# A change to a kernel

A Trainium2 kernel in Tile. Each change is traced through the code before it is run; then its result is given, and at the end why.

## The inputs

From the reference program:

~~~python
kernel_name = 'mk_cond_resid_d2_seqx_r2_c85c95'
~~~

The reference program's inputs, by name, type and shape:

~~~text
x: float32 [8, 512, 512]
cond_1024: float32 [8, 512]
L0_cond_base_layer: float32 [512, 512]
L0_cond_w1: float32 [512, 512]
L0_cond_b1: float32 [512]
L0_cond_w2: float32 [512, 8192]
L0_cond_b2: float32 [8192]
L0_cond_ln_g: float32 [512]
L0_cond_ln_b: float32 [512]
L1_cond_router_W: float32 [1024, 8]
L1_cond_router_bias: float32 [8]
L1_cond_w1: float32 [512, 1024]
L1_cond_w3: float32 [512, 1024]
L1_cond_w2: float32 [1024, 512]
L1_cond_W1e: float32 [8, 512, 512]
L1_cond_W2e: float32 [8, 512, 512]
~~~

## The kernel

This version passes the check below.

~~~python
from contextlib import ExitStack
import concourse.bass as bass
import concourse.tile as tile
from concourse import mybir
from concourse.masks import make_identity
from concourse._compat import with_exitstack
F32 = mybir.dt.float32
F16 = mybir.dt.float16
I32 = mybir.dt.int32
U32 = mybir.dt.uint32
AF = mybir.ActivationFunctionType
ALU = mybir.AluOpType
AX = mybir.AxisListType
P = 128
D = 512
NB = 8
NT = 32
NE = 8
HS = 1024
RANK = 8
NSLOT = 71
PRE = (0, 5, 3, 4, 1)
POST = (2, 6, 7)
LN_EPS = 1e-5
SX = 16.0
SBASE = 16.0
SXA = 64.0
SH = 64.0
SW = 1024.0
SZ = 4.0
SG = 0.25
PASSES = ((0, 0), (0, 1), (1, 0))
@with_exitstack
def cond_resid_kernel(
    ctx: ExitStack,
    tc: tile.TileContext,
    x: bass.AP,
    cond: bass.AP,
    base_layer: bass.AP,
    c_w1: bass.AP,
    c_b1: bass.AP,
    c_w2: bass.AP,
    c_b2: bass.AP,
    ln_g: bass.AP,
    ln_b: bass.AP,
    router_W: bass.AP,
    router_bias: bass.AP,
    s_w1: bass.AP,
    s_w3: bass.AP,
    s_w2: bass.AP,
    W1e: bass.AP,
    W2e: bass.AP,
    out: bass.AP,
):
    nc = tc.nc
    PSUM = bass.MemoryType.PSUM
    xf = x.flatten_outer_dims()
    cst = ctx.enter_context(tc.tile_pool(name="cst", bufs=1, side="left"))
    big = ctx.enter_context(tc.tile_pool(name="big", bufs=1, side="left"))
    dram = ctx.enter_context(tc.tile_pool(name="dram", bufs=1, space=bass.MemoryType.DRAM))
    ps = ctx.enter_context(tc.tile_pool(name="ps", bufs=1, space=PSUM))
    x2d = dram.tile([NT * P, 2 * D], F16, name="x2d")
    bd = dram.tile([NB * 4 * P, D], F32, name="bd")
    yd = dram.tile([NSLOT * P, D], F32, name="yd")
    def bank(tag, bufs, name, shape=(P, 512), dtype=F32):
        return ps.tile(list(shape), dtype, tag=tag, bufs=bufs, name=name)
    def split(hi, lo, src, scale):
        nc.scalar.activation(hi, src, AF.Copy, scale=scale)
        nc.vector.scalar_tensor_tensor(lo, src, scale, hi, op0=ALU.mult, op1=ALU.subtract)
    identF = cst.tile([P, P], F32, name="identF")
    make_identity(nc, identF)
    identH = cst.tile([P, P], F16, name="identH")
    nc.vector.tensor_copy(identH, identF)
    iotaF = cst.tile([P, P], F32, name="iotaF")
    iotaH = cst.tile([P, P], F16, name="iotaH")
    tokF = cst.tile([P, NT], F32, name="tokF")
    ones = cst.tile([P, P], F16, name="ones")
    nc.vector.memset(ones, 1.0)
    tri = cst.tile([P, P], F16, name="tri")
    nc.gpsimd.affine_select(
        out=tri, in_=ones, compare_op=ALU.is_gt, fill=0.0, base=0, pattern=[[1, P]], channel_multiplier=-1
    )
    bias8 = cst.tile([P, NE], F32, name="bias8")
    s_all = cst.tile([P, NT, NE], F32, name="s_all")
    idf = cst.tile([P, NT, 2], F32, name="idf")
    r16 = cst.tile([P, 4, 16], F16, name="r16")
    tb = cst.tile([P, NB, NE], F32, name="tb")
    sl = cst.tile([P, 2, NT], U32, name="sl")
    gate = cst.tile([P, 2, NT], F32, name="gate")
    ids = cst.tile([P, NSLOT], U32, name="ids")
    eidx = cst.tile([1, NSLOT], I32, name="eidx")
    xt = big.tile([P, NB, 4, 2, 4, P], F16, name="xt")
    ws1 = big.tile([P, 2, 4, HS], F16, name="ws1")
    ws3 = big.tile([P, 2, 4, HS], F16, name="ws3")
    ws2 = big.tile([P, 2, 8, D], F16, name="ws2")
    wk = ctx.enter_context(tc.tile_pool(name="wk", bufs=1, side="left", reuse_waits="tile"))
    w2e = xt.rearrange("p e t h c m -> p e (t h c m)").rearrange("p e (h c o) -> p e h c o", h=2, c=4)
    w2st = ws1.rearrange("p a c n -> p (a c n)").bitcast(F32).rearrange("p (n w) -> p n w", n=4)
    w2hl = ws3.rearrange("p a c n -> p (a c n)").rearrange("p (n h w) -> p n h w", n=4, h=2)
    ws2v = ws2.rearrange("p a f o -> p (a f o)")
    xbp = ws2v[:, 0 : NB * 4 * 96].rearrange("p (b c m) -> p b c m", b=NB, c=4)
    y0a = ws2v[:, 4096:8192].bitcast(F32).rearrange("p (t o) -> p t o", t=4)
    def transposed(dst, src):
        nc.sync.dma_start_transpose(dst, src)
    def stile(tag, bufs, name, shape=(P, D), dtype=F32):
        return wk.tile(list(shape), dtype, tag=tag, bufs=bufs, name=name)
    def shared_blocks(blocks):
        prev = None
        def second(lo, hi):
            b, f, a, py, _ = prev
            for t in range(lo, hi):
                for i, (ha, hw) in enumerate(PASSES):
                    nc.tensor.matmul(
                        py[t],
                        a[:, ha, t * P : (t + 1) * P],
                        ws2[:, hw, f, :],
                        start=(f == 0 and i == 0),
                        stop=(f == 7 and i == 2),
                    )
        def finished():
            b, f, _, py, finish = prev
            if f == 7:
                for t in range(4):
                    finish(b, t, py[t])
        py = None
        for b, xsrc, finish in blocks:
            for f in range(8):
                pp = []
                for i, w in enumerate((ws1, ws3)):
                    pp.append(bank(("p1", "p3")[i], 1, f"pp{b}_{f}_{i}"))
                    n = 0
                    for c in range(4):
                        for hw, hx in PASSES:
                            nc.tensor.matmul(
                                pp[i],
                                w[:, hw, c, f * P : (f + 1) * P],
                                xsrc[:, :, hx, c, :],
                                start=(n == 0),
                                stop=(n == 11),
                            )
                            n += 1
                    yield b, f, i
                s = stile("s", 2, f"s{b}_{f}")
                nc.scalar.activation(s, pp[0], AF.Silu, scale=1.0 / SW)
                mark["dve"] = nc.vector.tensor_tensor(s, pp[1], s, op=ALU.mult)
                a = stile("aT", 2, f"a{b}_{f}", (P, 2, D), F16)
                split(a[:, 0, :], a[:, 1, :], s, SG / SW)
                if prev is not None:
                    second(0, 2)
                    yield b, f, 2
                    second(2, 4)
                    finished()
                    yield b, f, 3
                if f == 0:
                    py = [bank("py", 4, f"py{b}_{t}") for t in range(4)]
                prev = (b, f, a, py, finish)
        yield None
        second(0, 4)
        finished()
    mark = {}
    KS = 1.0 / (SG * SW * 3.0)
    def finish_pre(b, t, py):
        r0 = b * 512 + t * P
        xh = stile("fx", 2, f"fxh{b}_{t}", (P, 2, D), F16)
        nc.sync.dma_start(xh.rearrange("p h c -> p (h c)"), x2d[r0 : r0 + P, :])
        acc = stile("fx", 2, f"facc{b}_{t}")
        nc.vector.scalar_tensor_tensor(acc, py, KS, xh[:, 0, :], op0=ALU.mult, op1=ALU.add)
        nc.vector.tensor_tensor(acc, acc, xh[:, 1, :], op=ALU.add)
        nc.sync.dma_start(bd[r0 : r0 + P, :], acc)
    with ExitStack() as c12:
        p12 = c12.enter_context(tc.tile_pool(name="p12", bufs=1, side="right", reuse_waits="tile"))
        y0r = p12.tile([P, 2, 4, D], F32, name="y0r")
        def y0_of(b, t):
            if b == 0:
                return y0a[:, t, :]
            if b < 3:
                return y0r[:, b - 1, t, :]
            v = xt[:, b + 3].rearrange("p t h c m -> p (t h c m)").bitcast(F32)
            return v[:, t * D : (t + 1) * D]
        iotaI = p12.tile([P, P], I32, tag="sz", bufs=4, name="iotaI")
        nc.gpsimd.iota(iotaI, pattern=[[1, P]], base=0, channel_multiplier=0)
        nc.vector.tensor_copy(iotaF, iotaI)
        nc.vector.tensor_copy(iotaH, iotaI)
        tokI = p12.tile([P, NT], I32, tag="sz", bufs=4, name="tokI")
        nc.gpsimd.iota(tokI, pattern=[[P, NT]], base=-2048, channel_multiplier=1)
        nc.vector.tensor_copy(tokF, tokI)
        cond_sb = p12.tile([NB, D], F32, tag="x2", bufs=2, name="cond_sb")
        nc.sync.dma_start(cond_sb, cond)
        gb = p12.tile([NB, 2, D], F32, tag="stg", bufs=3, name="gb")
        nc.sync.dma_start(gb[:, 0, :], ln_g[None, :].to_broadcast([NB, D]))
        nc.sync.dma_start(gb[:, 1, :], ln_b[None, :].to_broadcast([NB, D]))
        b1sb = p12.tile([P, 4], F32, name="b1sb")
        rwsb = p12.tile([P, 8, NE], F32, name="rwsb")
        b2sb = p12.tile([P, 2, 4, RANK], F32, name="b2sb")
        bw = p12.tile([P, 2, 4, D], F16, name="bw")
        def base_weights(h):
            st = w2st[:, h, :].rearrange("p (c o) -> p c o", c=2)
            nc.sync.dma_start(
                st, base_layer[h * 256 : (h + 1) * 256, :].rearrange("(c p) o -> p c o", p=P)
            )
            for i in range(2):
                c = 2 * h + i
                d = st[:, i, c * P : (c + 1) * P]
                nc.vector.scalar_tensor_tensor(d, identF, 2.0, d, op0=ALU.mult, op1=ALU.add)
                split(bw[:, 0, c, :], bw[:, 1, c, :], st[:, i, :], SBASE)
        def x_load(b, h):
            xs = p12.tile([P, 2, D], F32, tag="stg", bufs=3, name=f"xs{b}_{h}")
            r0 = b * 512 + h * 256
            nc.sync.dma_start(xs, xf[r0 : r0 + 256, :].rearrange("(t p) c -> p t c", p=P))
            return xs
        def x_turn(b, h, xs):
            for i in range(2):
                t = 2 * h + i
                pt = bank(("tr", "rs")[t % 2], 1, f"xp{b}_{t}", (P, 4, P))
                for c in range(4):
                    nc.tensor.transpose(pt[:, c, :], xs[:, i, c * P : (c + 1) * P], identF)
                split(xt[:, b, t, 0], xt[:, b, t, 1], pt, SX)
        def x_block(b):
            for h in range(2):
                x_turn(b, h, x_load(b, h))
        def base_mm(po, b, t, stop):
            n = 0
            for c in range(4):
                for hx, hb in PASSES:
                    nc.tensor.matmul(
                        po,
                        xt[:, b, t, hx, c, :],
                        bw[:, hb, c, :],
                        start=(n == 0),
                        stop=(stop and n == 11),
                    )
                    n += 1
        def base_block(b):
            for t in range(4):
                po = bank(("p1", "p3")[t % 2], 1, f"pb{b}_{t}")
                base_mm(po, b, t, True)
                nc.scalar.activation(y0_of(b, t), po, AF.Copy, scale=1.0 / (SX * SBASE))
        xs0 = x_load(0, 0)
        base_weights(0)
        xs1 = x_load(0, 1)
        base_weights(1)
        with nc.allow_non_contiguous_dma(reason="small vectors"):
            nc.sync.dma_start(b1sb, c_b1.rearrange("(c p) -> p c", p=P))
        x_turn(0, 0, xs0)
        x_turn(0, 1, xs1)
        stats = p12.tile([NB, 6], F32, name="stats")
        nc.vector.bn_stats(stats, cond_sb)
        mv = p12.tile([NB, 2], F32, name="mv")
        nc.vector.bn_aggr(mv, stats)
        ve = p12.tile([NB, 1], F32, name="ve")
        nc.vector.tensor_scalar_add(ve, mv[:, 1:2], LN_EPS)
        rec = p12.tile([NB, 1], F32, name="rec")
        nc.vector.reciprocal(rec, ve)
        rs0 = p12.tile([NB, 1], F32, name="rs0")
        nc.scalar.activation(rs0, rec, AF.Sqrt)
        tn = p12.tile([NB, 1], F32, name="tn")
        nc.vector.tensor_mul(tn, rs0, rs0)
        nc.vector.tensor_mul(tn, tn, ve)
        nc.vector.tensor_scalar(tn, tn, -0.5, 1.5, op0=ALU.mult, op1=ALU.add)
        rs = p12.tile([NB, 1], F32, name="rs")
        nc.vector.tensor_mul(rs, rs0, tn)
        ae = p12.tile([NB, D], F32, tag="x2", bufs=2, name="ae")
        nc.vector.tensor_scalar(ae, cond_sb, mv[:, 0:1], rs, op0=ALU.subtract, op1=ALU.mult)
        nc.vector.tensor_mul(ae, ae, gb[:, 0, :])
        nc.vector.tensor_add(ae, ae, gb[:, 1, :])
        cT = p12.tile([P, 2, 4, NB], F32, name="cT")
        pct = bank("py", 4, "pct", (P, 2, 4, NB))
        for i, src in enumerate((ae, cond_sb)):
            for c in range(4):
                nc.tensor.transpose(pct[:, i, c, :], src[:, c * P : (c + 1) * P], identF[:NB, :NB])
        nc.vector.tensor_copy(cT, pct)
        pht = bank("py", 4, "pht", (P, 4, NB))
        for h in range(2):
            st = p12.tile([P, 4, 256], F32, tag="stg", bufs=3, name=f"w1st{h}")
            nc.sync.dma_start(
                st, c_w1[:, h * 256 : (h + 1) * 256].rearrange("(c p) j -> p c j", p=P)
            )
            for i in range(2):
                for c in range(4):
                    nc.tensor.matmul(
                        pht[:, 2 * h + i, :],
                        st[:, c, i * P : (i + 1) * P],
                        cT[:, 0, c, :],
                        start=(c == 0),
                        stop=(c == 3),
                    )
        hF = p12.tile([P, 4, NB], F32, name="hF")
        for j in range(4):
            nc.scalar.activation(hF[:, j, :], pht[:, j, :], AF.Gelu, bias=b1sb[:, j : j + 1])
        h16 = p12.tile([P, 4, 16], F16, name="h16")
        split(h16[:, :, 0:8], h16[:, :, 8:16], hF, SH)
        with nc.allow_non_contiguous_dma(reason="small vectors"):
            nc.sync.dma_start(rwsb, router_W.rearrange("(c p) e -> p c e", p=P))
            nc.sync.dma_start(b2sb, c_b2.rearrange("(a c p r) -> p a c r", a=2, p=P, r=RANK))
        nc.sync.dma_start(bias8, router_bias[None, :].to_broadcast([P, NE]))
        split(r16[:, :, 0:8], r16[:, :, 8:16], rwsb[:, 0:4, :], SW)
        ptl = bank("py", 4, "ptl", (NB, NE))
        for c in range(4):
            nc.tensor.matmul(
                ptl, cT[:, 1, c, :], rwsb[:, 4 + c, :], start=(c == 0), stop=(c == 3)
            )
        tl = p12.tile([NB, NE], F32, name="tl")
        nc.vector.tensor_copy(tl, ptl)
        tld = p12.tile([NB, NB, NE], F32, name="tld")
        nc.vector.tensor_tensor(
            tld,
            tl[:, None, :].to_broadcast([NB, NB, NE]),
            identF[:NB, :NB, None].to_broadcast([NB, NB, NE]),
            op=ALU.mult,
        )
        ones8 = p12.tile([NB, P], F32, name="ones8")
        nc.vector.memset(ones8, 1.0)
        ptb = bank("py", 4, "ptb", (P, NB, NE))
        nc.tensor.matmul(ptb, ones8, tld, start=True, stop=True)
        nc.vector.tensor_copy(tb, ptb)
        pxw = [bank("py", 4, f"pxw{a}", (P, 4, RANK, 16)) for a in range(2)]
        xab = [p12.tile([P, 4 * RANK, NB], F32, tag="sz", bufs=4, name=f"xab{a}") for a in range(2)]
        xap = p12.tile([P, NB, 4, 96], F16, name="xap")
        nc.gpsimd.memset(xap.rearrange("p b c m -> p (b c m)").bitcast(F32), 0.0)
        nc.gpsimd.memset(xbp.rearrange("p b c m -> p (b c m)").bitcast(F32), 0.0)
        xbt = p12.tile([96, NB, D], F16, name="xbt")
        def w2_piece(n):
            a, ch, kc = n // 16, (n // 4) % 4, n % 4
            st, wh = w2st[:, n % 4, :], w2hl[:, n % 4]
            c0 = a * 4096 + ch * 1024
            nc.sync.dma_start(st, c_w2[kc * P : (kc + 1) * P, c0 : c0 + 1024])
            split(wh[:, 0, :], wh[:, 1, :], st, SW)
            for r in range(RANK):
                for hw in range(2):
                    nc.tensor.matmul(
                        pxw[a][:, ch, r, :],
                        wh[:, hw, :].rearrange("p (d r) -> p r d", r=RANK)[:, r, :],
                        h16[:, kc, :],
                        start=(ch == 0 and kc == 0 and r == 0 and hw == 0),
                        stop=(ch == 3 and kc == 3 and r == RANK - 1 and hw == 1),
                        skip_group_check=True,
                    )
        def w2_end(a):
            xr = p12.tile([P, 4 * RANK, NB], F32, tag="x2", bufs=2, name=f"xr{a}")
            nc.vector.tensor_reduce(
                xr, pxw[a].rearrange("p c r (h b) -> p (c r) b h", h=2), AX.X, ALU.add
            )
            nc.vector.scalar_tensor_tensor(
                xab[a],
                xr,
                1.0 / (SH * SW),
                b2sb[:, a].rearrange("p c r -> p (c r)")[:, :, None].to_broadcast([P, 4 * RANK, NB]),
                op0=ALU.mult,
                op1=ALU.add,
            )
            v = xab[a].rearrange("p (c r) b -> p b c r", c=4)
            dst = (xap, xbp)[a]
            hi = dst[:, :, :, 0:8]
            nc.scalar.activation(hi, v, AF.Copy, scale=SXA)
            lo = dst[:, :, :, 8:16] if a == 0 else dst[:, :, :, 64:72]
            for c in range(4):
                nc.vector.scalar_tensor_tensor(
                    lo[:, :, c], v[:, :, c], SXA, hi[:, :, c], op0=ALU.mult, op1=ALU.subtract
                )
            if a == 0:
                for g in (32, 64):
                    nc.vector.tensor_copy(dst[:, :, :, g : g + 16], dst[:, :, :, 0:16])
            else:
                for g in (8, 32, 40):
                    nc.vector.tensor_copy(dst[:, :, :, g : g + 8], hi)
                nc.vector.tensor_copy(dst[:, :, :, 72:80], lo)
                for b in range(NB):
                    pt = bank(("tr", "rs")[b % 2], 1, f"xbtp{b}", (96, 4, P), F16)
                    for c in range(4):
                        nc.tensor.transpose(pt[:, c, :], xbp[:, b, c, :], identH)
                    nc.vector.tensor_copy(xbt[:, b, :], pt.rearrange("p c o -> p (c o)"))
        for b in range(5):
            x_block(b + 1)
            for n in range(8 * b - 1 if b else 0, 8 * b + 7):
                if n < 32:
                    w2_piece(n)
                    if n == 15:
                        w2_end(0)
                    if n == 31:
                        w2_end(1)
            base_block(b)
        szs = {}
        def lowrank_z(b, tag):
            pz = bank(tag, 4 if tag == "py" else 1, f"pz{b}", (96, 512))
            n = 0
            for c in range(4):
                for hx in range(2):
                    nc.tensor.matmul(pz, xap[:, b, c, :], xt[:, b, :, hx, c, :], start=(n == 0), stop=(n == 7))
                    n += 1
            szs[b] = sz = p12.tile([96, 512], F16, tag="sz", bufs=4, name=f"sz{b}")
            k = SZ / (SX * SXA)
            nc.scalar.activation(sz, pz, AF.Copy, scale=k)
            nc.vector.scalar_tensor_tensor(
                sz[32:64, :], pz[32:64, :], k, sz[32:64, :], op0=ALU.mult, op1=ALU.subtract
            )
        def x2_tile(b, t, fused, tag="tr", po=None):
            if po is None:
                po = bank(tag, 1, f"pl{b}_{t}")
                if fused:
                    base_mm(po, b, t, False)
            nc.tensor.matmul(po, szs[b][:, t * P : (t + 1) * P], xbt[:, b, :], start=not fused, stop=True)
            xh = p12.tile([P, 2, D], F16, tag="x2h", bufs=3, name=f"x2h{b}_{t}")
            if fused:
                split(xh[:, 0, :], xh[:, 1, :], po, 1.0 / (SX * SBASE))
            else:
                x2 = p12.tile([P, D], F32, tag="x2", bufs=2, name=f"x2_{b}_{t}")
                nc.vector.scalar_tensor_tensor(
                    x2, po, 1.0 / (SZ * SXA), y0_of(b, t), op0=ALU.mult, op1=ALU.add
                )
                split(xh[:, 0, :], xh[:, 1, :], x2, 1.0)
            r0 = b * 512 + t * P
            xh = xh.rearrange("p h c -> p (h c)")
            transposed(xt[:, b, t].rearrange("p h c m -> p (h c) m"), xh)
            nc.sync.dma_start(x2d[r0 : r0 + P, :], xh)
        def scores(b, t):
            for c in range(4):
                for hx in range(2):
                    nc.tensor.matmul(
                        prt[:, b, t, :],
                        xt[:, b, t, hx, c, :],
                        r16[:, c, :],
                        start=(c == 0 and hx == 0),
                        stop=(c == 3 and hx == 1),
                    )
            if t == 3:
                lg = s_all[:, 4 * b : 4 * b + 4, :]
                nc.vector.tensor_reduce(
                    lg, prt[:, b].rearrange("p t (h e) -> p t e h", h=2), AX.X, ALU.add
                )
                nc.vector.scalar_tensor_tensor(
                    lg,
                    lg,
                    1.0 / SW,
                    tb[:, b : b + 1, :].to_broadcast([P, 4, NE]),
                    op0=ALU.mult,
                    op1=ALU.add,
                )
        def x_late(b, t):
            xs = p12.tile([P, D], F32, tag="stg", bufs=3, name=f"xs{b}_{t}")
            r0 = b * 512 + t * P
            nc.sync.dma_start(xs, xf[r0 : r0 + P, :])
            xh = p12.tile([P, 2, D], F16, tag="x2h", bufs=3, name=f"xh{b}_{t}")
            split(xh[:, 0, :], xh[:, 1, :], xs, SX)
            transposed(
                xt[:, b, t].rearrange("p h c m -> p (h c) m"), xh.rearrange("p h c -> p (h c)")
            )
        def load_shared(n):
            st = p12.tile([P, 1024], F32, tag="stg", bufs=3, name=f"wst{n}")
            if n < 8:
                w, dst, c = (s_w1, ws1, n) if n < 4 else (s_w3, ws3, n - 4)
                nc.sync.dma_start(st, w[c * P : (c + 1) * P, :])
                split(dst[:, 0, c, :], dst[:, 1, c, :], st, SW)
            else:
                f = 2 * (n - 8)
                sv = st.rearrange("p (f o) -> p f o", f=2)
                nc.sync.dma_start(
                    sv, s_w2[f * P : (f + 2) * P, :].rearrange("(f p) o -> p f o", p=P)
                )
                split(ws2[:, 0, f : f + 2, :], ws2[:, 1, f : f + 2, :], sv, SW)
        for n in range(8):
            load_shared(n)
        ctx.enter_context(tc.manual_schedule(engines={mybir.EngineType.PE}))
        pls = [bank("py", 4, f"pl5_{t}") for t in range(2)]
        lowrank_z(0, "tr")
        for t in range(2):
            base_mm(pls[t], 5, t, False)
        lowrank_z(5, "rs")
        for t in range(4):
            x2_tile(0, t, False, ("tr", "rs", "p1", "p3")[t])
        for n in range(8, 12):
            load_shared(n)
        pls += [bank("py", 4, f"pl5_{t}") for t in range(2, 4)]
        for t in range(2, 4):
            base_mm(pls[t], 5, t, False)
        for t in range(4):
            x2_tile(5, t, True, po=pls[t])
        prt = bank("rs", 1, "prt", (P, NB, 4, 16))
        for t in range(4):
            scores(0, t)
        steps = []
        for b, fused in ((3, False), (4, False), (1, False), (2, False), (6, True), (7, True)):
            steps.append((lowrank_z, b, "tr"))
            steps += [(x2_tile, b, t, fused) for t in range(4)]
        late = [(x_late, b, t) for b in (6, 7) for t in range(4)]
        waiting = [(5, t) for t in range(4)]
        flow = shared_blocks([(b, xt[:, b], finish_pre) for b in PRE])
        fresh = []
        while steps or waiting:
            b, f, place = next(flow)
            if place == 0:
                for w in waiting:
                    scores(*w)
                waiting, fresh = fresh, []
            if steps:
                step, *args = steps.pop(0)
                step(*args)
                if step is x2_tile:
                    fresh.append(args[:2])
            if len(steps) <= 20 and late:
                step, *args = late.pop(0)
                step(*args)
            if not steps and not waiting:
                waiting, fresh = fresh, []
    p3 = ctx.enter_context(tc.tile_pool(name="p3", bufs=1, side="right", reuse_waits="tile"))
    w1t = p3.tile([P, NE, 2, 4, D], F16, name="w1t")
    w1v = w1t.rearrange("p e h c o -> p e (h c o)")
    def wtile(tag, bufs, name, shape=(P, D), dtype=F32):
        return p3.tile(list(shape), dtype, tag=tag, bufs=bufs, name=name)
    def dispatch():
        spare = w1v[:, 6:8].rearrange("p e n -> p (e n)")
        A, B = (
            spare[:, n : n + 1024].bitcast(F32).rearrange("p (a n) -> p a n", a=2)
            for n in (5120, 6144)
        )
        C = spare[:, 7168:8192].rearrange("p (a n) -> p a n", a=4)
        cn, sc = A[:, 0, :], A[:, 1, :]
        slm, tmp = B[:, 0, :], B[:, 1, :]
        nc.scalar.activation(s_all, s_all, AF.Sigmoid)
        sel = A[:, 0, :].rearrange("p (t e) -> p t e", e=NE)
        nc.vector.tensor_tensor(
            sel, s_all, bias8[:, None, :].to_broadcast([P, NT, NE]), op=ALU.add
        )
        mx = A[:, 1, :].rearrange("p (t e) -> p t e", e=NE)
        ix = B[:, 0, :].rearrange("p (t e) -> p t e", e=NE).bitcast(U32)
        for t in range(NT):
            nc.vector.max(mx[:, t, :], sel[:, t, :])
            nc.vector.max_index(ix[:, t, :], mx[:, t, :], sel[:, t, :])
        nc.vector.tensor_copy(idf, ix[:, :, 0:2])
        te = lambda a: a.rearrange("p (t e) -> p t e", e=NE)
        et = lambda a: a.rearrange("p (e t) -> p e t", t=NT)
        for k in range(2):
            nc.vector.tensor_tensor(
                te(C[:, k, :]),
                iotaF[:, None, 0:NE].to_broadcast([P, NT, NE]),
                idf[:, :, k : k + 1].to_broadcast([P, NT, NE]),
                op=ALU.is_equal,
            )
        nc.vector.tensor_add(C[:, 2, :], C[:, 0, :], C[:, 1, :])
        yield
        pd = bank("tr", 1, "pd", (P, 2, 256))
        nc.tensor.matmul(pd[:, 0, :], tri, C[:, 2, :], start=True, stop=True)
        nc.tensor.matmul(pd[:, 1, :], ones, C[:, 2, :], start=True, stop=True)
        nc.vector.tensor_copy(et(cn), te(pd[:, 1, :]).rearrange("p t e -> p e t"))
        nc.vector.tensor_tensor_scan(sc, cn, cn, 0.0, op0=ALU.add, op1=ALU.max)
        d8 = cst.tile([P, 6, NE], F32, name="d8")
        send, ne, nt, tinc, adj = (d8[:, i, :] for i in range(5))
        nc.vector.tensor_copy(send, et(sc)[:, :, NT - 1])
        nc.vector.tensor_copy(ne[:, 0:1], send[:, 0:1])
        nc.vector.tensor_tensor(ne[:, 1:], send[:, 1:], send[:, : NE - 1], op=ALU.subtract)
        n8 = cst.tile([P, NE], I32, name="n8")
        nc.vector.tensor_scalar_add(n8, ne, 127.0)
        nc.vector.tensor_single_scalar(n8, n8, 7, op=ALU.logical_shift_right)
        nc.vector.tensor_copy(nt, n8)
        nc.vector.tensor_tensor_scan(tinc, nt, nt, 0.0, op0=ALU.add, op1=ALU.max)
        nc.vector.tensor_tensor(adj, tinc, nt, op=ALU.subtract)
        nc.vector.scalar_tensor_tensor(adj, adj, 128.0, ne, op0=ALU.mult, op1=ALU.add)
        nc.vector.tensor_tensor(adj, adj, send, op=ALU.subtract)
        nc.vector.tensor_tensor(sc, sc, cn, op=ALU.subtract)
        nc.vector.tensor_tensor(
            et(sc), et(sc), adj[:, :, None].to_broadcast([P, NE, NT]), op=ALU.add
        )
        nc.vector.tensor_tensor(
            te(slm), te(pd[:, 0, :]), et(sc).rearrange("p e t -> p t e"), op=ALU.add
        )
        E = wtile("xg", 2, "dE", (P, 8, 2, NT))
        slf, sk = E[:, 0], E[:, 1]
        qrf, den = E[:, 2:4], E[:, 4:6].rearrange("p a b t -> p (a b) t")
        qr = E[:, 6:8].bitcast(U32)
        for k in range(2):
            nc.vector.tensor_tensor(tmp, slm, C[:, k, :], op=ALU.mult)
            nc.vector.tensor_reduce(slf[:, k, :], te(tmp), AX.X, ALU.add)
        nc.vector.tensor_copy(sl, slf)
        nc.vector.tensor_single_scalar(qr[:, 0], sl, 7, op=ALU.logical_shift_right)
        nc.vector.tensor_single_scalar(qr[:, 1], sl, 127, op=ALU.bitwise_and)
        nc.vector.tensor_copy(qrf, qr)
        cmp = (
            B[0:1].rearrange("p a b -> p (a b)").bitcast(F16)[:, : NSLOT * NE]
        ).rearrange("p (j e) -> p j e", e=NE)
        nc.vector.tensor_tensor(
            cmp,
            iotaF[0:1, 0:NSLOT, None].to_broadcast([1, NSLOT, NE]),
            tinc[0:1, None, :].to_broadcast([1, NSLOT, NE]),
            op=ALU.is_ge,
        )
        ef = C[0:1, 3, :].bitcast(F32)[:, :NSLOT]
        nc.vector.tensor_reduce(ef, cmp, AX.X, ALU.add)
        nc.vector.tensor_scalar_min(eidx, ef, float(NE - 1))
        rt = w1v[:, 4:6].rearrange("p e (n m) -> p (e n) m", m=P)
        qt = spare[:, : 2 * NT * NSLOT]
        qt = qt.rearrange("p (n j) -> p n j", j=NSLOT)
        H = NT // 2
        for k in range(2):
            for i in range(2):
                n0, ts = k * NT + i * H, slice(i * H, (i + 1) * H)
                nc.vector.tensor_tensor(
                    rt[:, n0 : n0 + H],
                    iotaH[:, None, :].to_broadcast([P, H, P]),
                    qrf[:, 1, k, ts, None].to_broadcast([P, H, P]),
                    op=ALU.is_equal,
                )
                q = qt[:, n0 : n0 + H]
                nc.vector.tensor_tensor(
                    q,
                    iotaH[:, None, :NSLOT].to_broadcast([P, H, NSLOT]),
                    qrf[:, 0, k, ts, None].to_broadcast([P, H, NSLOT]),
                    op=ALU.is_equal,
                )
                nc.vector.tensor_tensor(
                    q, q, tokF[:, ts, None].to_broadcast([P, H, NSLOT]), op=ALU.mult
                )
        for k in range(2):
            nc.vector.tensor_tensor(
                tmp, s_all.rearrange("p t e -> p (t e)"), C[:, k, :], op=ALU.mult
            )
            nc.vector.tensor_reduce(sk[:, k, :], te(tmp), AX.X, ALU.add)
        nc.vector.tensor_add(den[:, 0], sk[:, 0], sk[:, 1])
        nc.vector.tensor_scalar_add(den[:, 1], den[:, 0], 1e-9)
        nc.vector.reciprocal(den[:, 2], den[:, 1])
        nc.vector.tensor_single_scalar(den[:, 1], den[:, 0], 1e-9, op=ALU.is_gt)
        nc.vector.tensor_scalar(den[:, 3], den[:, 1], -0.5, 0.5, op0=ALU.mult, op1=ALU.add)
        nc.vector.tensor_mul(den[:, 2], den[:, 2], den[:, 1])
        for k in range(2):
            nc.vector.tensor_mul(gate[:, k, :], sk[:, k, :], den[:, 2])
            nc.vector.tensor_add(gate[:, k, :], gate[:, k, :], den[:, 3])
        nc.vector.tensor_scalar_mul(gate, gate, 1.0 / 3.0)
        yield
        pa = bank("tr", 1, "pa", (P, NSLOT))
        for n in range(2 * NT):
            nc.tensor.matmul(pa, rt[:, n], qt[:, n], start=(n == 0), stop=(n == 2 * NT - 1))
        nc.vector.tensor_scalar_add(ids, pa, 2048.0)
    def load_expert(src, dst, e, c):
        st = wtile("hT", 3, f"est{e}_{c}")
        nc.sync.dma_start(st, src[e, c * P : (c + 1) * P, :])
        split(dst[:, e, 0, c, :], dst[:, e, 1, c, :], st, SW)
    def ex_gather(j, xT):
        xg = wtile("xg", 2, f"xg{j}", (P, 2 * D), F16)
        nc.gpsimd.indirect_dma_start(
            out=xg,
            out_offset=None,
            in_=x2d,
            in_offset=bass.IndirectOffsetOnAxis(ap=ids[:, j : j + 1], axis=0),
        )
        transposed(xT.rearrange("p h c m -> p (h c) m"), xg)
        return xT
    sort = dispatch()
    next(sort)
    loads = [(W1e, w1t, e, c) for e in range(4) for c in range(4)]
    loads += [(W2e, w2e, e, c) for e in POST for c in range(4)]
    tail = [(W1e, w1t, e, c) for e in range(4, NE) for c in range(4)]
    xts = {}
    count = 0
    while True:
        at = next(flow)
        if at is None:
            break
        b, f, place = at
        count += 1
        if count == 8:
            next(sort)
        if count == 44:
            next(sort, None)
            loads += tail
        if f == 1 and place == 0 and b != PRE[0]:
            done = PRE[PRE.index(b) - 1]
            loads += [(W2e, w2e, done, c) for c in range(4)]
            if b == PRE[-1]:
                xts[0] = ex_gather(0, wtile("hT", 3, "xgt0", (P, 2, 4, P), F16))
        if place in (1, 3) and loads:
            load_expert(*loads.pop(0))
    while loads:
        load_expert(*loads.pop(0))
    def ex_mm(po, lhs, w, ev):
        n = 0
        for c in range(4):
            for hx, hw in PASSES:
                nc.tensor.matmul(
                    po,
                    lhs[:, hx, c, :],
                    w[:, bass.ds(ev, 1), hw, c, :].rearrange("p a o -> p (a o)"),
                    start=(n == 0),
                    stop=(n == 11),
                )
                n += 1
    LAG = 2
    hts, evs = {}, {}
    for j in range(NSLOT + LAG):
        if j + 1 < NSLOT:
            xT = stile("aT", 2, f"xgt{j + 1}", (P, 2, 4, P), F16)
            xts[j + 1] = ex_gather(j + 1, xT)
        if j < NSLOT:
            evs[j] = nc.tensor.value_load(eidx[0:1, j : j + 1], min_val=0, max_val=NE - 1)
            ph = bank(("p1", "p3")[j % 2], 1, f"ph{j}")
            ex_mm(ph, xts.pop(j), w1t, evs[j])
            g = stile("s", 2, f"g{j}")
            nc.scalar.activation(g, ph, AF.Gelu, scale=1.0 / SW)
            hh = stile("fx", 2, f"hh{j}", (P, 2, D), F16)
            split(hh[:, 0, :], hh[:, 1, :], g, 1.0)
            hts[j] = wtile("hT", 3, f"ht{j}", (P, 2, 4, P), F16)
            transposed(
                hts[j].rearrange("p h c m -> p (h c) m"), hh.rearrange("p h c -> p (h c)")
            )
        if j == 0:
            for _ in flow:
                pass
            for c in range(4):
                load_expert(W2e, w2e, PRE[-1], c)
        if j >= LAG:
            i = j - LAG
            po = bank("py", 4, f"pe{i}")
            ex_mm(po, hts.pop(i), w2e, evs.pop(i))
            y = stile("s", 2, f"y{i}")
            nc.scalar.activation(y, po, AF.Copy, scale=1.0 / SW)
            nc.sync.dma_start(yd[i * P : (i + 1) * P, :], y)
    np_ = len(POST)
    rows = w1v[:, np_:].rearrange("p e n -> p (e n)").bitcast(F32).rearrange(
        "p (n o) -> p n o", o=D
    )
    nrow = [0]
    def row():
        nrow[0] += 1
        return rows[:, 8 + (nrow[0] - 1) % (4 * (NE - np_) - 8), :]
    def fetch(n):
        ys = []
        if n // 4 in POST:
            acc = rows[:, POST.index(n // 4) % 2 * 4 + n % 4, :]
            xh = row().bitcast(F16)
            nc.sync.dma_start(xh, x2d[n * P : (n + 1) * P, :])
            nc.gpsimd.tensor_tensor(acc, xh[:, 0:D], xh[:, D : 2 * D], op=ALU.add)
        else:
            acc = row()
            nc.sync.dma_start(acc, bd[n * P : (n + 1) * P, :])
        for k in range(2):
            y = row()
            nc.gpsimd.indirect_dma_start(
                out=y,
                out_offset=None,
                in_=yd,
                in_offset=bass.IndirectOffsetOnAxis(ap=sl[:, k, n : n + 1], axis=0),
            )
            ys.append(y)
        return n, acc, ys
    def add_experts(n, acc, ys):
        with tc.issue_after(mark["dve"].ins):
            for k in range(2):
                nc.vector.scalar_tensor_tensor(
                    acc, ys[k], gate[:, k, n : n + 1], acc, op0=ALU.mult, op1=ALU.add
                )
    def result(n, acc):
        nc.sync.dma_start(out[n * P : (n + 1) * P, :], acc)
    accs = {}
    def finish_post(b, t, py):
        n = b * 4 + t
        acc = accs.pop(n)
        nc.vector.scalar_tensor_tensor(acc, py, KS, acc, op0=ALU.mult, op1=ALU.add)
        result(n, acc)
    for i, b in enumerate(POST):
        for t in range(4):
            r0 = b * 512 + t * P
            transposed(
                w1v[:, i, t * 1024 : (t + 1) * 1024].rearrange("p (i m) -> p i m", m=P),
                x2d[r0 : r0 + P, :],
            )
    pre = [4 * b + t for b in PRE for t in range(4)]
    queue = pre[:6] + [4 * POST[0] + t for t in range(4)] + pre[6:13]
    queue += [4 * POST[1] + t for t in range(4)] + pre[13:]
    queue += [4 * POST[2] + t for t in range(4)]
    turned = [w1v[:, i].rearrange("p (t h c m) -> p t h c m", t=4, h=2, c=4) for i in range(3)]
    fetched = []
    places = 0
    for at in shared_blocks([(b, turned[i], finish_post) for i, b in enumerate(POST)]):
        if at is None:
            continue
        places += 1
        if places % 2 == 0 and queue:
            fetched.append(fetch(queue.pop(0)))
        if places % 2 == 1 and (len(fetched) > 3 or fetched and not queue):
            n, acc, ys = fetched.pop(0)
            add_experts(n, acc, ys)
            if n // 4 in POST:
                accs[n] = acc
            else:
                result(n, acc)
    assert not queue and not fetched
_INS = [
    "x",
    "cond_1024",
    "L0_cond_base_layer",
    "L0_cond_w1",
    "L0_cond_b1",
    "L0_cond_w2",
    "L0_cond_b2",
    "L0_cond_ln_g",
    "L0_cond_ln_b",
    "L1_cond_router_W",
    "L1_cond_router_bias",
    "L1_cond_w1",
    "L1_cond_w3",
    "L1_cond_w2",
    "L1_cond_W1e",
    "L1_cond_W2e",
]
_OUTS = [((NT * P, D), "float32")]
def kernel(**inputs):
    import numpy as _np
    import concourse.bacc as _bacc
    import concourse.tile as _tile
    from concourse import mybir as _mybir
    from concourse.bass_utils import run_bass_kernel_spmd as _run
    nc = _bacc.Bacc("TRN2", target_bir_lowering=False, num_devices=1)
    arrays, args = {}, []
    for name in _INS:
        a = _np.ascontiguousarray(inputs[name])
        arrays[f"in_{name}_dram"] = a
        args.append(
            nc.dram_tensor(
                f"in_{name}_dram", a.shape, _mybir.dt.from_np(a.dtype), kind="ExternalInput"
            ).ap()
        )
    for i, (shape, dtype) in enumerate(_OUTS):
        dt = _mybir.dt.from_np(_np.dtype(dtype))
        args.append(nc.dram_tensor(f"out_{i}_dram", shape, dt, kind="ExternalOutput").ap())
    with _tile.TileContext(nc) as tc:
        cond_resid_kernel(tc, *args)
    r = _run(nc, [arrays], core_ids=[0])
    return r.results[0]["out_0_dram"].reshape(NB, NT * P // NB, D)
~~~

## The check

Each version is built for the chip and then run in the instruction-level simulator with its race detector on. The run must end, and the outputs must be finite and agree with the reference within bounds. A version can fail by a data race, a semaphore race, a deadlock, NaN or inf, wrong values, a read of memory that it has not written, or a refusal by the build. The simulator fills memory that was never written with NaN and refuses most reads of bytes that still belong to an earlier tile. Tile gives a tile its slot at its first write; tiles of one tag take their slots in the order in which the code first writes them, while other ready work may be reordered; a deadlock over slots is found when the kernel is built.

## Change 1, to the kernel above

~~~diff
--- before.py
+++ after.py
@@ -159,14 +159,20 @@
         finished()
     mark = {}
     KS = 1.0 / (SG * SW * 3.0)
+    rest = {}
+    def preload(b, t):
+        if t < 4:
+            rest[b, t] = wtile("xg", 2, f"rest{b}_{t}", (P, 2 * D), F16)
+            r0 = b * 512 + t * P
+            nc.sync.dma_start(rest[b, t], x2d[r0 : r0 + P, :])
     def finish_pre(b, t, py):
         r0 = b * 512 + t * P
-        xh = stile("fx", 2, f"fxh{b}_{t}", (P, 2, D), F16)
-        nc.sync.dma_start(xh.rearrange("p h c -> p (h c)"), x2d[r0 : r0 + P, :])
+        xh = rest.pop((b, t))
         acc = stile("fx", 2, f"facc{b}_{t}")
-        nc.vector.scalar_tensor_tensor(acc, py, KS, xh[:, 0, :], op0=ALU.mult, op1=ALU.add)
-        nc.vector.tensor_tensor(acc, acc, xh[:, 1, :], op=ALU.add)
+        nc.vector.scalar_tensor_tensor(acc, py, KS, xh[:, 0:D], op0=ALU.mult, op1=ALU.add)
+        nc.vector.tensor_tensor(acc, acc, xh[:, D : 2 * D], op=ALU.add)
         nc.sync.dma_start(bd[r0 : r0 + P, :], acc)
+        preload(b, t + 2)
     with ExitStack() as c12:
         p12 = c12.enter_context(tc.tile_pool(name="p12", bufs=1, side="right", reuse_waits="tile"))
         y0r = p12.tile([P, 2, 4, D], F32, name="y0r")
@@ -177,11 +183,11 @@
                 return y0r[:, b - 1, t, :]
             v = xt[:, b + 3].rearrange("p t h c m -> p (t h c m)").bitcast(F32)
             return v[:, t * D : (t + 1) * D]
-        iotaI = p12.tile([P, P], I32, tag="sz", bufs=4, name="iotaI")
+        iotaI = p12.tile([P, P], I32, tag="sz", bufs=6, name="iotaI")
         nc.gpsimd.iota(iotaI, pattern=[[1, P]], base=0, channel_multiplier=0)
         nc.vector.tensor_copy(iotaF, iotaI)
         nc.vector.tensor_copy(iotaH, iotaI)
-        tokI = p12.tile([P, NT], I32, tag="sz", bufs=4, name="tokI")
+        tokI = p12.tile([P, NT], I32, tag="sz", bufs=6, name="tokI")
         nc.gpsimd.iota(tokI, pattern=[[P, NT]], base=-2048, channel_multiplier=1)
         nc.vector.tensor_copy(tokF, tokI)
         cond_sb = p12.tile([NB, D], F32, tag="x2", bufs=2, name="cond_sb")
@@ -314,7 +320,7 @@
         nc.tensor.matmul(ptb, ones8, tld, start=True, stop=True)
         nc.vector.tensor_copy(tb, ptb)
         pxw = [bank("py", 4, f"pxw{a}", (P, 4, RANK, 16)) for a in range(2)]
-        xab = [p12.tile([P, 4 * RANK, NB], F32, tag="sz", bufs=4, name=f"xab{a}") for a in range(2)]
+        xab = [p12.tile([P, 4 * RANK, NB], F32, tag="sz", bufs=6, name=f"xab{a}") for a in range(2)]
         xap = p12.tile([P, NB, 4, 96], F16, name="xap")
         nc.gpsimd.memset(xap.rearrange("p b c m -> p (b c m)").bitcast(F32), 0.0)
         nc.gpsimd.memset(xbp.rearrange("p b c m -> p (b c m)").bitcast(F32), 0.0)
@@ -369,6 +375,20 @@
                     for c in range(4):
                         nc.tensor.transpose(pt[:, c, :], xbp[:, b, c, :], identH)
                     nc.vector.tensor_copy(xbt[:, b, :], pt.rearrange("p c o -> p (c o)"))
+        szs = {}
+        def lowrank_z(b, tag="py", bufs=4):
+            pz = bank(tag, bufs, f"pz{b}", (96, 512))
+            n = 0
+            for c in range(4):
+                for hx in range(2):
+                    nc.tensor.matmul(pz, xap[:, b, c, :], xt[:, b, :, hx, c, :], start=(n == 0), stop=(n == 7))
+                    n += 1
+            szs[b] = sz = p12.tile([96, 512], F16, tag="sz", bufs=6, name=f"sz{b}")
+            k = SZ / (SX * SXA)
+            nc.scalar.activation(sz, pz, AF.Copy, scale=k)
+            nc.vector.scalar_tensor_tensor(
+                sz[32:64, :], pz[32:64, :], k, sz[32:64, :], op0=ALU.mult, op1=ALU.subtract
+            )
         for b in range(5):
             x_block(b + 1)
             for n in range(8 * b - 1 if b else 0, 8 * b + 7):
@@ -379,20 +399,12 @@
                     if n == 31:
                         w2_end(1)
             base_block(b)
-        szs = {}
-        def lowrank_z(b, tag):
-            pz = bank(tag, 4 if tag == "py" else 1, f"pz{b}", (96, 512))
-            n = 0
-            for c in range(4):
-                for hx in range(2):
-                    nc.tensor.matmul(pz, xap[:, b, c, :], xt[:, b, :, hx, c, :], start=(n == 0), stop=(n == 7))
-                    n += 1
-            szs[b] = sz = p12.tile([96, 512], F16, tag="sz", bufs=4, name=f"sz{b}")
-            k = SZ / (SX * SXA)
-            nc.scalar.activation(sz, pz, AF.Copy, scale=k)
-            nc.vector.scalar_tensor_tensor(
-                sz[32:64, :], pz[32:64, :], k, sz[32:64, :], op0=ALU.mult, op1=ALU.subtract
-            )
+            if b == 2:
+                lowrank_z(0)
+                lowrank_z(1)
+            if b >= 2:
+                lowrank_z(b)
+        lowrank_z(5)
         def x2_tile(b, t, fused, tag="tr", po=None):
             if po is None:
                 po = bank(tag, 1, f"pl{b}_{t}")
@@ -459,12 +471,9 @@
                 split(ws2[:, 0, f : f + 2, :], ws2[:, 1, f : f + 2, :], sv, SW)
         for n in range(8):
             load_shared(n)
-        ctx.enter_context(tc.manual_schedule(engines={mybir.EngineType.PE}))
         pls = [bank("py", 4, f"pl5_{t}") for t in range(2)]
-        lowrank_z(0, "tr")
         for t in range(2):
             base_mm(pls[t], 5, t, False)
-        lowrank_z(5, "rs")
         for t in range(4):
             x2_tile(0, t, False, ("tr", "rs", "p1", "p3")[t])
         for n in range(8, 12):
@@ -475,19 +484,18 @@
         for t in range(4):
             x2_tile(5, t, True, po=pls[t])
         prt = bank("rs", 1, "prt", (P, NB, 4, 16))
-        for t in range(4):
-            scores(0, t)
+        ctx.enter_context(tc.manual_schedule(engines={mybir.EngineType.PE}))
         steps = []
         for b, fused in ((3, False), (4, False), (1, False), (2, False), (6, True), (7, True)):
-            steps.append((lowrank_z, b, "tr"))
+            if fused:
+                steps.append((lowrank_z, b, "tr", 1))
             steps += [(x2_tile, b, t, fused) for t in range(4)]
         late = [(x_late, b, t) for b in (6, 7) for t in range(4)]
-        waiting = [(5, t) for t in range(4)]
+        waiting = [(b, t) for b in (0, 5) for t in range(4)]
+        fresh = []
         flow = shared_blocks([(b, xt[:, b], finish_pre) for b in PRE])
-        fresh = []
-        while steps or waiting:
-            b, f, place = next(flow)
-            if place == 0:
+        for b, f, place in flow:
+            if place == 0 or f == 7 and place > 0:
                 for w in waiting:
                     scores(*w)
                 waiting, fresh = fresh, []
@@ -496,11 +504,13 @@
                 step(*args)
                 if step is x2_tile:
                     fresh.append(args[:2])
-            if len(steps) <= 20 and late:
+            if len(steps) <= 17 and late:
                 step, *args = late.pop(0)
                 step(*args)
-            if not steps and not waiting:
-                waiting, fresh = fresh, []
+            if (f, place) == (7, 3):
+                break
+        for w in waiting + fresh:
+            scores(*w)
     p3 = ctx.enter_context(tc.tile_pool(name="p3", bufs=1, side="right", reuse_waits="tile"))
     w1t = p3.tile([P, NE, 2, 4, D], F16, name="w1t")
     w1v = w1t.rearrange("p e h c o -> p e (h c o)")
@@ -525,6 +535,8 @@
         for t in range(NT):
             nc.vector.max(mx[:, t, :], sel[:, t, :])
             nc.vector.max_index(ix[:, t, :], mx[:, t, :], sel[:, t, :])
+            if t % 8 == 7:
+                yield
         nc.vector.tensor_copy(idf, ix[:, :, 0:2])
         te = lambda a: a.rearrange("p (t e) -> p t e", e=NE)
         et = lambda a: a.rearrange("p (e t) -> p e t", t=NT)
@@ -536,12 +548,14 @@
                 op=ALU.is_equal,
             )
         nc.vector.tensor_add(C[:, 2, :], C[:, 0, :], C[:, 1, :])
-        yield
+        for _ in range(4):
+            yield
         pd = bank("tr", 1, "pd", (P, 2, 256))
         nc.tensor.matmul(pd[:, 0, :], tri, C[:, 2, :], start=True, stop=True)
         nc.tensor.matmul(pd[:, 1, :], ones, C[:, 2, :], start=True, stop=True)
         nc.vector.tensor_copy(et(cn), te(pd[:, 1, :]).rearrange("p t e -> p e t"))
         nc.vector.tensor_tensor_scan(sc, cn, cn, 0.0, op0=ALU.add, op1=ALU.max)
+        yield
         d8 = cst.tile([P, 6, NE], F32, name="d8")
         send, ne, nt, tinc, adj = (d8[:, i, :] for i in range(5))
         nc.vector.tensor_copy(send, et(sc)[:, :, NT - 1])
@@ -555,6 +569,7 @@
         nc.vector.tensor_tensor(adj, tinc, nt, op=ALU.subtract)
         nc.vector.scalar_tensor_tensor(adj, adj, 128.0, ne, op0=ALU.mult, op1=ALU.add)
         nc.vector.tensor_tensor(adj, adj, send, op=ALU.subtract)
+        yield
         nc.vector.tensor_tensor(sc, sc, cn, op=ALU.subtract)
         nc.vector.tensor_tensor(
             et(sc), et(sc), adj[:, :, None].to_broadcast([P, NE, NT]), op=ALU.add
@@ -562,13 +577,15 @@
         nc.vector.tensor_tensor(
             te(slm), te(pd[:, 0, :]), et(sc).rearrange("p e t -> p t e"), op=ALU.add
         )
-        E = wtile("xg", 2, "dE", (P, 8, 2, NT))
+        yield
+        E = A.rearrange("p a (n k t) -> p (a n) k t", k=2, t=NT)
         slf, sk = E[:, 0], E[:, 1]
         qrf, den = E[:, 2:4], E[:, 4:6].rearrange("p a b t -> p (a b) t")
         qr = E[:, 6:8].bitcast(U32)
         for k in range(2):
             nc.vector.tensor_tensor(tmp, slm, C[:, k, :], op=ALU.mult)
             nc.vector.tensor_reduce(slf[:, k, :], te(tmp), AX.X, ALU.add)
+        yield
         nc.vector.tensor_copy(sl, slf)
         nc.vector.tensor_single_scalar(qr[:, 0], sl, 7, op=ALU.logical_shift_right)
         nc.vector.tensor_single_scalar(qr[:, 1], sl, 127, op=ALU.bitwise_and)
@@ -585,12 +602,13 @@
         ef = C[0:1, 3, :].bitcast(F32)[:, :NSLOT]
         nc.vector.tensor_reduce(ef, cmp, AX.X, ALU.add)
         nc.vector.tensor_scalar_min(eidx, ef, float(NE - 1))
+        yield
         rt = w1v[:, 4:6].rearrange("p e (n m) -> p (e n) m", m=P)
         qt = spare[:, : 2 * NT * NSLOT]
         qt = qt.rearrange("p (n j) -> p n j", j=NSLOT)
-        H = NT // 2
+        H = NT // 4
         for k in range(2):
-            for i in range(2):
+            for i in range(4):
                 n0, ts = k * NT + i * H, slice(i * H, (i + 1) * H)
                 nc.vector.tensor_tensor(
                     rt[:, n0 : n0 + H],
@@ -598,6 +616,7 @@
                     qrf[:, 1, k, ts, None].to_broadcast([P, H, P]),
                     op=ALU.is_equal,
                 )
+                yield
                 q = qt[:, n0 : n0 + H]
                 nc.vector.tensor_tensor(
                     q,
@@ -608,11 +627,13 @@
                 nc.vector.tensor_tensor(
                     q, q, tokF[:, ts, None].to_broadcast([P, H, NSLOT]), op=ALU.mult
                 )
+                yield
         for k in range(2):
             nc.vector.tensor_tensor(
                 tmp, s_all.rearrange("p t e -> p (t e)"), C[:, k, :], op=ALU.mult
             )
             nc.vector.tensor_reduce(sk[:, k, :], te(tmp), AX.X, ALU.add)
+        yield
         nc.vector.tensor_add(den[:, 0], sk[:, 0], sk[:, 1])
         nc.vector.tensor_scalar_add(den[:, 1], den[:, 0], 1e-9)
         nc.vector.reciprocal(den[:, 2], den[:, 1])
@@ -623,7 +644,8 @@
             nc.vector.tensor_mul(gate[:, k, :], sk[:, k, :], den[:, 2])
             nc.vector.tensor_add(gate[:, k, :], gate[:, k, :], den[:, 3])
         nc.vector.tensor_scalar_mul(gate, gate, 1.0 / 3.0)
-        yield
+        for _ in range(6):
+            yield
         pa = bank("tr", 1, "pa", (P, NSLOT))
         for n in range(2 * NT):
             nc.tensor.matmul(pa, rt[:, n], qt[:, n], start=(n == 0), stop=(n == 2 * NT - 1))
@@ -643,30 +665,30 @@
         transposed(xT.rearrange("p h c m -> p (h c) m"), xg)
         return xT
     sort = dispatch()
-    next(sort)
     loads = [(W1e, w1t, e, c) for e in range(4) for c in range(4)]
     loads += [(W2e, w2e, e, c) for e in POST for c in range(4)]
     tail = [(W1e, w1t, e, c) for e in range(4, NE) for c in range(4)]
     xts = {}
-    count = 0
-    while True:
-        at = next(flow)
+    preload(PRE[0], 0)
+    preload(PRE[0], 1)
+    for at in flow:
         if at is None:
             break
         b, f, place = at
-        count += 1
-        if count == 8:
-            next(sort)
-        if count == 44:
-            next(sort, None)
+        if (b, f, place) == (PRE[-1], 6, 3):
+            xts[0] = ex_gather(0, wtile("hT", 3, "xgt0", (P, 2, 4, P), F16))
+        if (f, place) == (7, 0):
+            preload(b, 0)
+            preload(b, 1)
+        if next(sort, 0) == 0:
             loads += tail
+            tail = []
         if f == 1 and place == 0 and b != PRE[0]:
             done = PRE[PRE.index(b) - 1]
             loads += [(W2e, w2e, done, c) for c in range(4)]
-            if b == PRE[-1]:
-                xts[0] = ex_gather(0, wtile("hT", 3, "xgt0", (P, 2, 4, P), F16))
         if place in (1, 3) and loads:
             load_expert(*loads.pop(0))
+    assert not tail
     while loads:
         load_expert(*loads.pop(0))
     def ex_mm(po, lhs, w, ev):
~~~

### Trace

**Step 1. The hunks in order.**
- `finish_pre` takes its x2 rows from `rest`. `preload` writes a 2048 B tile in p3 tag "xg" (2 slots) by DMA from `x2d`. Tag "fx" loses `fxh`.
- Tag "sz" goes from 4 to 6 slots.
- `lowrank_z` moves ahead of the block loop. Blocks 0-5 use PSUM tag "py" and run at b = 2, 3, 4 and after the loop. Blocks 6 and 7 keep "tr".
- `manual_schedule` for PE starts later, after `prt` is declared.
- `scores(0, t)` joins `waiting`. The first flow loop now runs to (7, 3) of block 0. The late threshold is 17.
- `dispatch` gets many yields, `E` becomes a view of `A`, and H becomes 8.
- The second flow loop steps `sort` once per yield, calls `preload`, and moves `ex_gather(0, ...)` to (PRE[-1], 6, 3).

**Step 2. Space.** "sz" tiles are at most 1 KiB, so p12 grows by 2048 B. The left side is cst about 5184, big 114688 and wk 12288, together 132160 B. p12 comes to about 69664 B, a total of 201824. The Trainium skill's SBUF page puts the usable size near 208 KiB, so about 11 KiB remain. p3 is 65536 + 4096 + 6144 = 75776, total 207936, leaving about 4,900 B. It is unchanged, since `dE` and the `rest` tiles are each 2048 B in the same tag.

**Step 3. Early `lowrank_z`: are its inputs written?** Pieces run 0..6, 7..14, 15..22, 23..30, then 31. At b == 2, n == 15 calls `w2_end(0)`, which fills `xap` before `lowrank_z(0)`. By then `x_block(3)` has run, so xt 0..3 exist. Block 5 is turned at b == 4 and `lowrank_z(5)` follows the loop. No `x2_tile` has overwritten any xt yet, so every pz reads the original x.

**Step 4. "py" slots.** `pxw[1]` is first written at n = 16 and held until n = 31. `pxw[0]` is freed by its reduce at n = 15. Does pz3, at b = 3, need `pxw[1]`'s slot? Slots come from a free pool: three rotate among pz0..pz4, each freed by the ACT and DVE reads of its own pz. The open accumulation group of `pxw[1]` has a bank to itself, so the `start` of a pz clears no bit of it.

**Step 5. "sz" slots.** First writes are iotaI, tokI, xab0, sz0, sz1, sz2, sz3, xab1, sz4, sz5. Once the first three are released, sz0..3, xab1 and sz4 make six. sz5 waits for xab1, whose readers are in `w2_end(1)`, traced earlier and independent of any sz. sz6 waits for sz0, read by `x2_tile(0, t)`. No cycle follows.

**Step 6. First flow loop by hand.** There are 16 + 10 = 26 steps. Yields are 2 for f = 0 and 4 for each of f = 1..7, 30 in all. Steps 1-4 are x2 of block 3 and 5-8 of block 4. After yield 9, 17 steps remain, so `x_late(6, 0)` starts there. y0 of blocks 3 and 4 lives in xt[:, 6] and xt[:, 7]; their last reads are at yields 4 and 8. The late loads end at yield 16, and `lowrank_z(6)` is step 17. The threshold is exact.

**Step 7. Do all scores run?** Step 26 falls on (6, 3). At (7, 0) `waiting` becomes block 7's four tiles; at (7, 1) they are scored. The trailing `waiting + fresh` is empty. Each `scores` group is eight consecutive matmuls in manual PE order, so another group's `start` in the prt bank meets no partial sum. `prt` takes "rs" at its first write; the last earlier "rs" tile, pl0_1, is read by its own x2 operation. The `break` leaves the generator alive because `flow` names it.

**Step 8. `E` over `A`.** A is [P, 2, 256]; with k = 2 and t = 32, n = 4, giving [P, 8, 2, 32] contiguous. E[:, 0:4] covers `cn` and E[:, 4:8] covers `sc`. The last read of `sc` is the `slm` write and `cn` dies sooner. sel and mx are dead once `C` and `idf` are formed. qt uses 64 × 71 = 4544 elements, below A's start at 5120. cmp spans slm and 28 words of tmp, both dead or rewritten later.

**Step 9. Yields of `sort`.** 4 + 4 + 1 + 1 + 1 + 1 + 1 + 16 + 1 + 6 = 36. The 37th `next` writes `ids` and returns 0, at block 3, f = 1. `tail` is queued only then, so experts 4..7 overwrite rt, qt and E after their last reads. H = 8 with four i covers 32 columns per k. `assert not tail` holds: the flow has 128 more yields. `ex_gather(0)` comes long after `ids`.

**Step 10. `rest` keys.** (0, 0) and (0, 1) are loaded by hand after `wtile` exists. `finish_pre(0, t)` runs in block 5's f = 0, and each call with t < 2 loads t + 2. Blocks 5, 3, 4, 1 load 0 and 1 at (7, 0). Every pop finds its key, and the x2d rows were written in the first loop.

**Step 11. Can "xg" deadlock?** Around the end the first-write order is xg0, rest1_0, rest1_1, xg1, rest1_2, rest1_3, xg2. rest1_1 waits for xg0's transpose, which is independent. At j = 0, `ex_gather(1, ...)` finds both slots held by rest1_0 and rest1_1, whose readers are traced later, in `for _ in flow`. Does anything those readers need wait for xg1? The PE order is `ex_mm` for j = 0, which reads xgt0, then `second(0, 4)`, which reads a1_7. xgt1 uses the aT slot of a1_6, already finished. facc1_0 needs an "fx" slot: hh0 holds one and the old facc has drained to `bd`. So `finish_pre(1, 0)` runs and frees a slot for xg1; the next call frees one for rest1_2. xgt1's transpose on SP waits, but nothing `finish_pre(1, 0)` needs sits behind it: rest1_0's DMA was issued at (7, 0). The chain closes without a cycle.

**Step 12. Later PE manual start.** The base matmuls of block 5 and x2 of blocks 0 and 5 may now be reordered on PE. Their tags tr, rs, p1, p3 and py are each freed by local ACT and DVE reads, and Tile keeps same-bank order.

**Step 13. Weighing.** No certain fault was found. The riskiest new access is xg1's gather with both "xg" slots held by later-read tiles; the order `ex_mm`, then `second`, then `finish_pre(1, 0)` closes it. A build-time deadlock there is the leading residual risk, and a pass is forecast.

Verdict before the run: it passes the check (chance of passing: 80 in 100).

### Result

The version passed the check.

## Why change 1 passed

A near version deadlocked:

~~~text
DeadlockException: Deadlock detected!
Tile rest1_2_4565 (needed by I-4566, InstDMACopy from kernel.py::167) is waiting for a slot of tag 'xg' of pool 'p3' (bufs=2); all of that tag's slots are held by rest1_0_4530, rest1_1_4532.
If the tiles on a line above must be live at the same time, raise bufs= for their tag or give some of them another tag.
  line 845, in kernel: with _tile.TileContext(nc) as tc:
~~~

From that version to this one:

~~~diff
--- before.py
+++ after.py
@@ -676,4 +676,6 @@
             break
         b, f, place = at
+        if (b, f, place) == (PRE[-1], 6, 3):
+            xts[0] = ex_gather(0, wtile("hT", 3, "xgt0", (P, 2, 4, P), F16))
         if (f, place) == (7, 0):
             preload(b, 0)
@@ -688,7 +690,4 @@
             load_expert(*loads.pop(0))
     assert not tail
-    preload(PRE[-1], 2)
-    preload(PRE[-1], 3)
-    xts[0] = ex_gather(0, wtile("hT", 3, "xgt0", (P, 2, 4, P), F16))
     while loads:
         load_expert(*loads.pop(0))
~~~

The tightest place is tag "xg", which has two slots. At (7, 0) of block 1, `preload(b, 0)` and `preload(b, 1)` take both. Their readers are in `finish_pre(1, t)`, which needs `py` from `second(0, 4)`. That runs only in `for _ in flow` at j = 0, and the code puts `ex_mm(ph, xts.pop(j), w1t, evs[j])` before it. Under `tc.manual_schedule` PE keeps that order, so expert tile 0 must arrive without waiting for `rest1_0` or `rest1_1`.

The line that ensures this is `if (b, f, place) == (PRE[-1], 6, 3):`, which gathers xg0 before (7, 0). xg0's slot is freed by its own transpose, and xg1 and rest1_2 then wait only for readers that can run.

The near version wrote rest1_2, rest1_3 and xg0 after the loop. Tiles of a tag are first written in code order, so xg0 stood behind rest1_2. That waited for `finish_pre(1, 0)`, which stood behind the PE work needing xgt0. The message names exactly rest1_2 waiting on rest1_0 and rest1_1; the PE leg comes from the code. Moving xg0 alone, or removing the two preloads alone, was not run.

The deciding rule, first writes in tag order, comes from the check's statement; the cycle follows from the code and the message.

On a chip. No chip run of this version is shown, and a pass in the simulator leaves that open.

The trace in hindsight. The forecast was right. Step 11 decided it: it lists xg0 before rest1_0 and rest1_1, has rest1_1 wait only for xg0's transpose, and follows `ex_mm`, `second`, `finish_pre(1, 0)` to a free slot. It does not say that the gather's placement at (6, 3) is what makes that list true.

Step 4 is false in "three rotate among pz0..pz4". pz4 is traced after `w2_end(1)` has read `pxw[1]`, so the restriction covers pz0..pz3 only; the conclusion stands.

Step 6 is false in "The threshold is exact". Block 6's late loads end at yield 12 and block 7's at yield 16, while `lowrank_z(6)` and `lowrank_z(7)` are steps 17 and 22, so a lower threshold would also keep the order. Step 10 is false in "the x2d rows were written in the first loop" for blocks 0 and 5, whose `x2_tile` calls stand before that loop. Neither changes the outcome.

The recounts hold: 69664 and 207936 B, 26 steps, 30 yields, 36 sort yields. Step 12 rests on "Tile keeps same-bank order", which is too broad: Tile serializes two engines on one bank of a tensor, but two TensorE accesses get queue order only. The pass settles the doubt about a build-time deadlock.

To carry over. When prefetch tiles share a slot tag with a tile that a fixed-order engine needs first, list the tag's first writes in code order and check that the needed tile comes before all of that tag's slots are held by tiles freed only by work behind it on that engine.
